# A change to a kernel

A Trainium2 kernel in raw Bass. Each change is traced through the code before it is run; then its result is given, and at the end why.

## The inputs

From the reference program:

~~~python
kernel_name = 'mk_macaron_d1_jaxref_r8_44c463'
~~~

The reference program's inputs, by name, type and shape:

~~~text
L0_attn_x: float32 [8, 256, 128]
L0_attn_w_qkv: float32 [3072, 128]
L0_attn_w_fproj: float32 [64, 32]
L0_attn_b_fproj: float32 [64]
L0_attn_w_out: float32 [128, 1024]
L0_attn_b_out: float32 [128]
L0_ffn_wg: float32 [64, 128]
L0_ffn_shared_w1: float32 [768, 128]
L0_ffn_shared_w2: float32 [128, 384]
L0_ffn_expert_w1: float32 [64, 768, 128]
L0_ffn_expert_w2: float32 [64, 128, 384]
~~~

## The kernel

This version passes the check below. Parts that the changes do not touch are left out, as marked.

~~~python
from contextlib import ExitStack
import numpy as np
import concourse.bass as bass
from concourse import mybir
F32 = mybir.dt.float32
BF16 = mybir.dt.bfloat16
I32 = mybir.dt.int32
U32 = mybir.dt.uint32
ALU = mybir.AluOpType
ACT = mybir.ActivationFunctionType
AX = mybir.AxisListType
P = 128
BATCH, SEQ, DIM = 8, 256, 128
TOKENS = BATCH * SEQ
TILES = TOKENS // P
TPB = SEQ // P
HEADS, DH, FREQS = 16, 64, 16
INNER = HEADS * DH
PAIRS = HEADS // 2
SCALE = DH ** -0.5
EXPERTS, TOPK, FFN, CAPACITY = 64, 8, 384, 160
# ... lines 22 to 26 left out
GT = GE * CAPACITY // P
GW = GE * CAPACITY
STEP_GROUPS = 2
STEP_EXPERTS = STEP_GROUPS * GE
STEPS = EXPERTS // STEP_EXPERTS
# ... lines 32 to 37 stand in the diff
EPS_F32 = float(np.finfo(np.float32).eps)
# ... lines 39 to 45 stand in the diff
        def sb(name, shape, dt=F32):
            return ctx.enter_context(nc.sbuf_tensor(f"{tag}_{name}", shape, dt))
        def sem(name):
            return ctx.enter_context(nc.semaphore(f"{tag}_{name}"))
# ... lines 50 to 56 stand in the diff
        xn_stored = sem("xn_stored")
        with ExitStack() as rctx:
            def rsb(name, shape, dt=F32):
                return rctx.enter_context(nc.sbuf_tensor(f"{tag}_{name}", shape, dt))
            def rsem(name):
                return rctx.enter_context(nc.semaphore(f"{tag}_{name}"))
            xn = rsb("xn", [P, TILES, DIM])
            xnT = rsb("xnT", [P, TOKENS])
            sq = half_shared
            st = rsb("st", [P, 4, TILES])
            pexp = rsb("pexp", [P, TILES])
# ... lines 68 to 95 left out
            dv = rsem("dv")
            sqd = rsem("sqd")
            rstd = rsem("rstd")
            exped = rsem("exped")
            tps = rsem("tps")
# ... lines 101 to 112 left out
            LOGB, RANKB, TRB, HB, OB, INVB = 0, 0, 2, 2, 6, 7
# ... lines 114 to 117 left out
            with nc.Block() as block:
                @block.sync
                def _(sp):
                    sp.dma_start(shsb[:, :], shw).then_inc(w_in, 16)
                    sp.dma_start(wgsb[:, :], wg).then_inc(w_in, 16)
                    for e in range(STEP_EXPERTS):
                        sp.dma_start(ring[:, e, :], wexp[e]).then_inc(w_landed[e], 16)
                    sp.wait_ge(dv, 6)
                    sp.dma_start(xn_dram.rearrange("(t p) d -> p t d", p=P), xn[:, :, :]).then_inc(xn_stored, 16)
                    y0 = ydram.rearrange("(c p r) d -> c p (r d)", p=P, r=TOPK)
                    for c in range(TILES):
                        sp.dma_start(y0[c], zeros[:, :]).then_inc(zeroed, 16)
                    sp.wait_ge(w_in, 32)
                @block.gpsimd
                def _(pool):
                    nc.gpsimd.memset(pexp[:, :], -0.5).then_inc(pconst, 1)
                    nc.gpsimd.memset(pre[:, :, 0:8, :], 0.0).then_inc(pconst, 1)
                    nc.gpsimd.iota(rowc[:, :, :].rearrange("p t k -> p (t k)"), [[1, TILES * TOPK]], base=0,
                                   channel_multiplier=0, allow_small_or_imprecise_dtypes=True).then_inc(pconst, 1)
                    pool.wait_ge(pconst, 1)
                    pool.wait_ge(dv, 5)
                    nc.gpsimd.tensor_tensor(st[:, 3, :], st[:, 2, :], pexp[:, :], ALU.pow).then_inc(rstd, 1)
                    for c in range(FC * BLOCKS):
                        b, f = c // FC, c % FC
                        pool.wait_ge(sh_c, c + 1)
                        nc.gpsimd.tensor_tensor(hid[:, b % 2, f, :], hid[:, b % 2, f, :], sil[:, c % 2, :],
                                                ALU.mult).then_inc(sh_a, 1)
                @block.vector
                def _(v):
                    n = [0]
                    def step(ins):
                        n[0] += 1
                        ins.then_inc(dv, 1)
                        v.wait_ge(dv, n[0])
                    def bc(ap, m):
                        return ap.unsqueeze(2).to_broadcast([P, TILES, m])
# ... lines 154 to 156 left out
                    v.wait_ge(sqd, 1)
                    step(nc.vector.tensor_reduce(st[:, 1, :], sq[:, :, :], AX.X, ALU.add))
                    step(nc.vector.tensor_scalar(st[:, 2, :], st[:, 1, :], 1.0 / DIM, EPS_LN, ALU.mult, ALU.add))
                    v.wait_ge(rstd, 1)
                    step(nc.vector.tensor_tensor(xn[:, :, :], xn[:, :, :], bc(st[:, 3, :], DIM), ALU.mult))
                    for c in range(BLOCKS):
                        v.wait_ge(tps, c + 1)
                        nc.vector.tensor_copy(xnT[:, c * BLK:(c + 1) * BLK], ps[:, TRB + c, :]).then_inc(tsb, 1)
# ... lines 165 to 172 left out
                    for t in range(TILES):
                        last = nc.vector.max(top[:, t, :], gate[:, t, :])
                    step(last)
                    for t in range(TILES):
                        last = nc.vector.max_index(topi[:, t, :], top[:, t, :], gate[:, t, :])
                    step(last)
                    step(nc.vector.tensor_copy(topf[:, :, :], topi[:, :, :]))
                    for t in range(TILES):
                        last = nc.vector.match_replace(work[:, t, :], top[:, t, :], gate[:, t, :], -1.0)
# ... lines 182 to 196 left out
                    for q in range(QUARTERS):
                        v.wait_ge(topr_in, q + 1)
                        last = nc.vector.tensor_tensor(
# ... lines 200 to 226 left out
                    with v.Fori(0, OT) as i:
                        for h in range(2):
# ... lines 229 to 235 left out
                            nc.vector.tensor_tensor(oh_m[:, h, :, :], iota_c[:, :, :], bk(lo_t[:, 1, :, :], COLS),
                                                    ALU.is_equal).then_inc(dv, 1)
                            v.wait_ge(dv, base + t + 1)
                            nc.vector.tensor_tensor(oh_c[:, h, 0:COLS, :], oh_m[:, h, :, :],
                                                    tokp1[:, :].unsqueeze(1).to_broadcast([P, COLS, TOPK]), ALU.mult)
                            nc.vector.tensor_tensor(oh_c[:, h, COLS:, :], oh_m[:, h, :, :],
                                                    bk(rowc[:, bass.ds(t, 1), :], COLS), ALU.mult).then_inc(oh, 1)
# ... lines 243 to 260 left out
                def _(pe):
                    nc.tensor.matmul(ps[:, INVB, 0:2 * COLS], zeros[:, 0:P // 2].bitcast(BF16),
                                     zeros[:, 0:COLS].bitcast(BF16), start=True, stop=True).then_inc(inv, 2)
                    pe.wait_ge(dv, 6)
                    for t in range(TILES):
                        mm = nc.tensor.transpose(ps[:, TRB + t // 4, (t % 4) * P:(t % 4 + 1) * P], xn[:, t, :],
                                                 ident[:, :])
                        if t % 4 == 3:
                            mm.then_inc(tps, 1)
# ... lines 270 to 276 left out
                    def up(c):
                        b, f, h = c // FC, c % FC, c % 2
                        if c == 0:
                            pe.wait_ge(tsb, BLOCKS)
# ... lines 281 to 322 left out
                def _(act):
                    act.wait_ge(dv, 3)
                    nc.scalar.activation(sq[:, :, :], xn[:, :, :], ACT.Square).then_inc(sqd, 1)
                    act.wait_ge(dv, 8)
                    nc.scalar.activation(gate[:, :, :], work[:, :, :], ACT.Exp).then_inc(exped, 1)
                    def repeat(q):
                        act.wait_ge(dv, 14)
                        nc.scalar.copy(
                            topr[:, :, :, :].rearrange("p t k e -> p (t k) e")[:, q * QC:(q + 1) * QC],
                            topf[:, :, :].rearrange("p t k -> p (t k)")[:, q * QC:(q + 1) * QC].unsqueeze(
                                2).to_broadcast([P, QC, EXPERTS])).then_inc(topr_in, 1)
# ... lines 334 to 337 left out
                    act.wait_ge(dv, 4)
                    for c in range(FC * BLOCKS):
# ... lines 340 to 346 left out
                        nc.scalar.copy(hid[:, b % 2, f, :], ps[:, HB + 2 * (c % 2), :]).then_inc(sh_c, 1)
# ... lines 348 to 352 left out
        with ExitStack() as ectx:
            def esb(name, shape, dt=F32):
                return ectx.enter_context(nc.sbuf_tensor(f"{tag}_{name}", shape, dt))
            def esem(name):
                return ectx.enter_context(nc.semaphore(f"{tag}_{name}"))
# ... lines 358 to 366 left out
            passed = esem("passed")
# ... lines 368 to 380 left out
            XB, HB, OB, GB = 0, 2, 6, 7
            with nc.Block() as block:
                @block.sync
                def _(sp):
                    with sp.Fori(1, STEPS) as i:
                        for e in range(STEP_EXPERTS):
                            sp.wait_ge(ob, STEP_EXPERTS * (i - 1) + e + 1)
                            sp.dma_start(ring[:, e, :], wexp[bass.ds(STEP_EXPERTS * i + e, 1), :, :].rearrange(
                                "e p c -> (e p) c")).then_inc(w_landed[e], 16)
                @block.gpsimd
                def _(pool):
                    def gather(i, g):
# ... lines 393 to 395 left out
                        nc.gpsimd.tensor_copy(tk[:, g, :], take[:, bass.ds(G * GT, GT)]).then_inc(tk_in, 1)
                        pool.wait_ge(tk_in, G + 1)
                        pool.sem_inc(passed, 1)
                        for s in range(GT):
                            nc.gpsimd.indirect_dma_start(
                                xg[:, g, s, :], None, xn_dram, bass.IndirectOffsetOnAxis(tk[:, g, s:s + 1], 0),
                                bounds_check=TOKENS - 1, oob_is_err=False).then_inc(got[g], 16)
                    def scatter(i, g):
# ... lines 404 to 406 left out
                        nc.gpsimd.tensor_copy(pt[:, g, :], put[:, bass.ds(G * GT, GT)]).then_inc(pt_in, 1)
                        pool.wait_ge(pt_in, G + 1)
                        pool.wait_ge(og_s, 2 * G + 2)
                        pool.sem_inc(passed, 1)
# ... lines 411 to 431 left out
                def _(pe):
# ... lines 433 to 472 left out
                    def step(i, first, last):
                        for e in range(STEP_EXPERTS):
                            g, r = e // GE, e % GE
                            if r == 2 and not (last and g == SG - 1):
                                turn_in(*((i, g + 1) if g < SG - 1 else (i + 1, 0)))
                            if e < STEP_EXPERTS - 1:
                                up(i, e + 1)
                            elif not last:
                                up(i + 1, 0)
                            down(i, e)
                            if r in (0, 1) and not (first and g == 0):
                                turn_out(*((i, g - 1) if g else (i - 1, SG - 1)), r)
# ... lines 485 to 494 left out
                def _(act):
# ... lines 496 to 515 left out
                    def step(i, first, last):
                        for e in range(STEP_EXPERTS):
                            g, r = e // GE, e % GE
                            if r == 2 and not (last and g == SG - 1):
                                group_in(*((i, g + 1) if g < SG - 1 else (i + 1, 0)))
                            if e < STEP_EXPERTS - 1:
                                silu(i, e + 1)
                            elif not last:
                                silu(i + 1, 0)
                            if r in (0, 1) and not (first and g == 0):
                                group_out(*((i, g - 1) if g else (i - 1, SG - 1)), r)
# ... lines 527 to 536 left out
                def _(v):
                    nc.vector.tensor_tensor(x[:, :, :], x[:, :, :], half_shared[:, :, :], ALU.add)
                    def product(i, e):
# ... lines 540 to 542 left out
                        nc.vector.tensor_tensor(hid[:, e % 2, :], sil[:, e % 2, :],
                                                ps[:, HB + 2 * (e % 2), 0:FC * CAPACITY], ALU.mult).then_inc(ac, 1)
# ... lines 545 to 551 left out
                    def step(i, first, last):
                        for e in range(STEP_EXPERTS):
                            if e < STEP_EXPERTS - 1:
                                product(i, e + 1)
                            elif not last:
                                product(i + 1, 0)
                            output(i, e)
                    product(0, 0)
                    step(0, True, False)
                    step(1, False, False)
# ... lines 562 to 606 stand in the diff
        def sb(name, shape, dt=F32):
            return ctx.enter_context(nc.sbuf_tensor(f"at_{name}", shape, dt))
        def sem(name):
            return ctx.enter_context(nc.semaphore(f"at_{name}"))
        QKW = 2 * P
        wq_sb = sb("wqkv", [P, PAIRS, 3 * P])
        wo_sb = sb("wout", [P, PAIRS, DIM])
        wf_sb = sb("wf", [2 * FREQS, QKW])
        four_sb = sb("four", [2 * FREQS, SEQ])
        bf_sb = sb("bf", [P, QKW])
        bo_sb = sb("bo", [P, DIM])
# ... lines 618 to 693 stand in the diff
        qT = sb("qT", [P, 2, SEQ])
        kT = sb("kT", [P, 2, 2, SEQ])
        nmax = sb("nmax", [P, 2, 2, TPB])
        rsum = sb("rsum", [P, 2, 2, TPB])
        rinv = sb("rinv", [P, 2, 2, TPB])
# ... lines 699 to 705 stand in the diff
        vev, tq = sem("vev"), sem("tq")
        qkev = sem("qkev")
        sc, mx, ex = sem("sc"), sem("mx"), sem("ex")
        rc, pn = sem("rc"), sem("pn")
        pt, pte = sem("pt"), sem("pte")
        pv, oev = sem("pv"), sem("oev")
        op, res, z = sem("op"), sem("res"), sem("z")
        QB, VB, TB, SB, PB, OB = 0, 1, 2, 3, 5, 7
        AHEAD = 3
        def pair(b, p, ahead):
            return (b, p + ahead) if p + ahead < PAIRS else (b + 1, p + ahead - PAIRS)
        def earlier(b, p, back):
# ... lines 718 to 737 stand in the diff
                    pool.wait_ge(fadd, u + 1)
                    nc.gpsimd.tensor_tensor(m1[:, p % 2, :], m1[:, p % 2, :],
                                            fenc[:, :, :].rearrange("p t c -> p (t c)"), ALU.add).then_inc(msum, 1)
                def batch(b, last):
# ... lines 742 to 751 stand in the diff
                batch(0, False)
                with pool.Fori(1, BATCH - 1) as b:
                    batch(b, False)
# ... lines 755 to 761 stand in the diff
                        mm = nc.tensor.matmul(ps[:, QB, t * QKW:(t + 1) * QKW], xs[:, t * P:(t + 1) * P],
# ... lines 763 to 772 stand in the diff
                    after(pe, qkev, u)
                    for half in range(2):
                        for t in range(TPB):
                            mm = nc.tensor.transpose(ps[:, TB, half * SEQ + t * P:half * SEQ + (t + 1) * P],
                                                     m1[:, p % 2, t * QKW + half * P:t * QKW + (half + 1) * P],
# ... lines 778 to 797 left out
                def values(b, p):
                    u = PAIRS * b + p
                    pe.wait_ge(vev, u + 1)
# ... lines 801 to 816 left out
                def batch(b, first, last):
                    for p in range(PAIRS):
                        scores(b, p, 0)
                        scores(b, p, 1)
                        if there(b, p, -1, first, last):
                            turn(*pair(b, p, 1))
                        if there(b, p, 1, first, last):
                            turn_p(*earlier(b, p, 1), 0)
# ... lines 825 to 832 stand in the diff
                            qkv(b + 1, p + AHEAD - PAIRS, xnext)
                        if p == 1 and not first:
                            pe.wait_ge(res, b)
                        if there(b, p, 1, first, last):
# ... lines 837 to 845 stand in the diff
                    batch(b, False, False)
                batch(BATCH - 1, False, True)
                for h in range(2):
                    turn_p(BATCH - 1, PAIRS - 1, h)
                values(BATCH - 1, PAIRS - 1)
                project(BATCH - 1)
            @block.vector
            def _(v):
                def rotate(b, p):
# ... lines 855 to 860 left out
                    nc.vector.tensor_tensor(
                        m2[:, p % 2, :].rearrange("p (h s i) -> p h s i", h=4 * TPB, s=2), q[:, :, ::-1, :],
                        sin[:, :, :].rearrange("p t (h s i) -> p (t h) s i", h=4, s=2), ALU.mult).then_inc(rope, 1)
                def maximum(b, p, h):
                    u = PAIRS * b + p
                    v.wait_ge(sc, 2 * u + h + 1)
                    nc.vector.tensor_reduce(nmax[:, p % 2, h, :], ps[:, SB + h, :].rearrange("p (t k) -> p t k", t=TPB),
                                            AX.X, ALU.max, negate=True).then_inc(mx, 1)
                def normalise(b, p, h):
                    u = PAIRS * b + p
                    v.wait_ge(ex, 2 * u + h + 1)
                    nc.vector.reciprocal(rinv[:, p % 2, h, :], rsum[:, p % 2, h, :]).then_inc(rc, 1)
                    v.wait_ge(rc, 2 * u + h + 1)
                    for t in range(TPB):
# ... lines 875 to 886 stand in the diff
                        maximum(b, p, 0)
                        maximum(b, p, 1)
                        normalise(b, p, 0)
# ... lines 890 to 901 stand in the diff
                def take_v(b, p):
                    u = PAIRS * b + p
                    act.wait_ge(vp, u + 1)
# ... lines 905 to 910 stand in the diff
                    after(act, sc, 2 * (u - 1))
                    nc.scalar.copy(qT[:, p % 2, :], ps[:, TB, 0:SEQ])
                    for h in range(2):
                        r = slice(h * DH, (h + 1) * DH)
                        mm = nc.scalar.copy(kT[r, p % 2, h, :], ps[r, TB, SEQ:])
# ... lines 916 to 925 left out
                def take_p(b, p, h):
# ... lines 927 to 929 left out
                    nc.scalar.copy(pT[:, h, :, :].rearrange("p j q -> p (j q)"), ps[:, PB + h, :]).then_inc(pte, 1)
                def take_o(b, p):
# ... lines 932 to 935 left out
                    nc.scalar.copy(oT[:, p, :], ps[:, OB, 0:SEQ]).then_inc(oev, 1)
                def batch(b, first, last):
                    for p in range(PAIRS):
                        if there(b, p, 2, first, last):
                            take_o(*earlier(b, p, 2))
                        exps(b, p, 0)
                        if there(b, p, -1, first, last):
                            take_qk(*pair(b, p, 1))
# ... lines 944 to 952 stand in the diff
                take_qk(0, 0)
                batch(0, True, False)
                with act.Fori(1, BATCH - 1) as b:
                    batch(b, False, False)
                batch(BATCH - 1, False, True)
# ... lines 958 to 961 left out
def build(nc, t, out):
    with ExitStack() as ctx:
        def sb(name, shape, dt=F32):
            return ctx.enter_context(nc.sbuf_tensor(name, shape, dt))
        ps = ctx.enter_context(nc.psum_tensor("ps", [P, 8, BLK], F32))
        x = sb("x", [P, TILES, DIM])
        ident = sb("ident", [P, P])
# ... lines 969 to 971 left out
        before = sb("before", [P, P], BF16)
# ... lines 973 to 975 left out
        xn_dram = nc.dram_tensor("xn_rows", [TOKENS, DIM], F32, kind="Internal").ap()
        y_dram = [nc.dram_tensor(f"y_rows{i}", [YROWS, DIM], F32, kind="Internal").ap() for i in range(2)]
        x_in = ctx.enter_context(nc.semaphore("x_in"))
        c0 = ctx.enter_context(nc.semaphore("c0"))
        with nc.Block() as block:
            @block.sync
            def _(sp):
                sp.dma_start(x[:, :, :], t["x"].rearrange("(t p) d -> p t d", p=P)).then_inc(x_in, 16)
                sp.wait_ge(x_in, 16)
            @block.vector
            def _(v):
                nc.vector.memset(zeros[:, :], 0.0)
                nc.vector.memset(ones_bf[:, :], 1.0)
            @block.gpsimd
            def _(pool):
                nc.gpsimd.memset(ident[:, :], 1.0).then_inc(c0, 1)
                nc.gpsimd.memset(before[:, :], 1.0).then_inc(c0, 1)
                nc.gpsimd.iota(iota_e[:, :], [[1, EXPERTS]], base=0, channel_multiplier=0,
                               allow_small_or_imprecise_dtypes=True)
                nc.gpsimd.iota(iota_p[:, :, :], [[1, P], [0, TOPK]], base=0, channel_multiplier=0,
                               allow_small_or_imprecise_dtypes=True)
                nc.gpsimd.iota(iota_c[:, :, :], [[1, COLS], [0, TOPK]], base=0, channel_multiplier=0,
                               allow_small_or_imprecise_dtypes=True)
                nc.gpsimd.iota(tokp1[:, :], [[0, TOPK]], base=1, channel_multiplier=1,
                               allow_small_or_imprecise_dtypes=True)
                pool.wait_ge(c0, 2)
                nc.gpsimd.affine_select(out=ident[:, :], in_=ident[:, :], compare_op=ALU.is_equal, fill=0.0, base=0,
                                        pattern=[[-1, P]], channel_multiplier=1)
                nc.gpsimd.affine_select(out=before[:, :], in_=before[:, :], compare_op=ALU.is_gt, fill=0.0, base=0,
# ... lines 1005 to 1014 stand in the diff
    ang = np.repeat(pos * freqs.astype(np.float32), 2, axis=1)
    sin, cos = np.sin(ang), np.cos(ang)
    sign = np.where(np.arange(DH) < DH // 2, -1.0, 1.0).astype(np.float32)
    pf = pos * np.arange(1, FREQS + 1, dtype=np.float32)
    four = np.concatenate([np.sin(pf), np.cos(pf)], axis=1).T
    def tile(a):
        a = a.reshape(TPB, P, DH).transpose(1, 0, 2).astype(np.float32)
        return np.concatenate([np.float32(SCALE) * a] * 2 + [a] * 2, axis=2)
    return tile(cos), tile(sin * sign), np.ascontiguousarray(four).astype(np.float32)
def kernel(L0_attn_x, L0_attn_w_qkv, L0_attn_w_fproj, L0_attn_b_fproj, L0_attn_w_out, L0_attn_b_out, L0_ffn_wg,
# ... lines 1025 to 1031 stand in the diff
    wqkv = np.asarray(L0_attn_w_qkv).reshape(3, PAIRS, P, DIM).transpose(3, 1, 0, 2).reshape(DIM, PAIRS, 3 * P)
    wout = np.asarray(L0_attn_w_out).T.reshape(PAIRS, P, DIM).transpose(1, 0, 2)
    wf = np.asarray(L0_attn_w_fproj).T
    bf = np.asarray(L0_attn_b_fproj)
# ... lines 1036 to 1043 stand in the diff
        "bo": np.broadcast_to(np.asarray(L0_attn_b_out), (P, DIM)),
        "cos": cos, "sin": sin, "four": four,
    }
    arrays = {n: np.ascontiguousarray(a) for n, a in arrays.items()}
    nc = bacc.Bacc("TRN2", target_bir_lowering=False, num_devices=1)
    t = {n: nc.dram_tensor(f"in_{n}", a.shape, mybir.dt.from_np(a.dtype), kind="ExternalInput").ap()
# ... lines 1050 to 1054 left out
~~~

## The check

Each version is built for the chip and then run in the instruction-level simulator with its race detector on. The run must end, and the outputs must be finite and agree with the reference within bounds. A version can fail by a data race, a semaphore race, a deadlock, NaN or inf, wrong values, a read of memory that it has not written, or a refusal by the build. The simulator fills memory that was never written with NaN and refuses most reads of bytes that still belong to an earlier tile.

## Change 1, to the kernel above

~~~diff
--- before.py
+++ after.py
@@ -32,6 +32,7 @@
 BLK = 512
 BLOCKS = TOKENS // BLK
 YROWS = TOKENS * TOPK
+YB = 2
 RANK_CAP = 240.0
 FAR = 32768.0
 EPS_LN = 1e-5
@@ -39,7 +40,7 @@
 def after(eng, sem, count):
     if not isinstance(count, int) or count > 0:
         eng.wait_ge(sem, count)
-def ffn(nc, x, consts, w, ydram, xn_dram, ps, tag, out_dram=None):
+def experts(nc, x, wk, consts, w, ydram, xn_dram, ps, tag):
     wexp, shw, wg = w
     ident, iota_e, iota_p, iota_c, before, ones_bf, tokp1, zeros = consts
     with ExitStack() as ctx:
@@ -50,7 +51,6 @@
         ring = sb("ring", [P, STEP_EXPERTS, WCOLS])
         take = sb("take", [P, COLS], I32)
         put = sb("put", [P, COLS], I32)
-        wk = sb("wk", [P, TILES, TOPK])
         w_landed = [sem(f"w_landed{i}") for i in range(STEP_EXPERTS)]
         half_shared = sb("half_shared", [P, TILES, DIM])
         zeroed = sem("zeroed")
@@ -562,45 +562,38 @@
                     with v.Fori(2, STEPS - 1) as i:
                         step(i, False, False)
                     step(STEPS - 1, False, True)
-        with ExitStack() as cctx:
-            YB = 4
-            yt = cctx.enter_context(nc.sbuf_tensor(f"{tag}_yt", [P, 2, YB, TOPK * DIM], F32))
-            y_in = [cctx.enter_context(nc.semaphore(f"{tag}_y_in{q}")) for q in range(2)]
-            summed = cctx.enter_context(nc.semaphore(f"{tag}_summed"))
-            stored = cctx.enter_context(nc.semaphore(f"{tag}_stored"))
-            ysrc = ydram.rearrange("(c p r) d -> c p (r d)", p=P, r=TOPK)
-            QS = TILES // YB
-            with nc.Block() as block:
-                @block.sync
-                def _(sp):
-                    for q in range(QS):
-                        if q >= 2:
-                            sp.wait_ge(summed, TOPK * (q - 1))
-                        sp.dma_start(yt[:, q % 2, :, :], ysrc[q * YB:(q + 1) * YB].rearrange("c p w -> p c w")
-                                     ).then_inc(y_in[q % 2], 16)
-                    if out_dram is not None:
-                        dst = out_dram.rearrange("(t p) d -> p t d", p=P)
-                        for q in range(QS):
-                            sp.wait_ge(summed, TOPK * (q + 1))
-                            sp.dma_start(dst[:, q * YB:(q + 1) * YB, :], x[:, q * YB:(q + 1) * YB, :]
-                                         ).then_inc(stored, 16)
-                        sp.wait_ge(stored, 16 * QS)
-                @block.vector
-                def _(v):
-                    n = 0
-                    for q in range(QS):
-                        v.wait_ge(y_in[q % 2], 16 * (q // 2 + 1))
-                        for k in range(TOPK):
-                            if k:
-                                v.wait_ge(summed, n)
-                            for j in range(YB):
-                                t = q * YB + j
-                                last = nc.vector.scalar_tensor_tensor(
-                                    x[:, t, :], yt[:, q % 2, j, k * DIM:(k + 1) * DIM], wk[:, t, k:k + 1],
-                                    x[:, t, :], ALU.mult, ALU.add)
-                            n += 1
-                            last.then_inc(summed, 1)
-def attention(nc, x, attn_w, consts, ps):
+def weighted_sum(nc, x, wk, ydram, out_dram):
+    with ExitStack() as ctx:
+        yt = ctx.enter_context(nc.sbuf_tensor("ws_yt", [P, TILES, TOPK * DIM], F32))
+        y_in = [ctx.enter_context(nc.semaphore(f"ws_y_in{q}")) for q in range(TILES // YB)]
+        summed = ctx.enter_context(nc.semaphore("ws_summed"))
+        stored = ctx.enter_context(nc.semaphore("ws_stored"))
+        ysrc = ydram.rearrange("(c p r) d -> p c (r d)", p=P, r=TOPK)
+        dst = out_dram.rearrange("(t p) d -> p t d", p=P)
+        with nc.Block() as block:
+            @block.sync
+            def _(sp):
+                for q in range(TILES // YB):
+                    sp.dma_start(yt[:, q * YB:(q + 1) * YB, :], ysrc[:, q * YB:(q + 1) * YB, :]).then_inc(y_in[q], 16)
+                for q in range(TILES // YB):
+                    sp.wait_ge(summed, TOPK * (q + 1))
+                    sp.dma_start(dst[:, q * YB:(q + 1) * YB, :], x[:, q * YB:(q + 1) * YB, :]).then_inc(stored, 16)
+                sp.wait_ge(stored, 16 * (TILES // YB))
+            @block.vector
+            def _(v):
+                n = 0
+                for q in range(TILES // YB):
+                    v.wait_ge(y_in[q], 16)
+                    for k in range(TOPK):
+                        if k:
+                            v.wait_ge(summed, n)
+                        for t in range(q * YB, (q + 1) * YB):
+                            last = nc.vector.scalar_tensor_tensor(
+                                x[:, t, :], yt[:, t, k * DIM:(k + 1) * DIM], wk[:, t, k:k + 1], x[:, t, :],
+                                ALU.mult, ALU.add)
+                        n += 1
+                        last.then_inc(summed, 1)
+def attention(nc, x, wk, ydram, attn_w, consts, ps):
     wqkv, wout, wf, bf, bo, tabs, four = attn_w
     ident = consts[0]
     with ExitStack() as ctx:
@@ -618,76 +611,14 @@
         cos = sb("cos", [P, TPB, QKW])
         sin = sb("sin", [P, TPB, QKW])
         fenc = sb("fenc", [P, TPB, QKW])
-        xall = sb("xall", [P, TOKENS])
         xcur = sb("xcur", [P, SEQ])
         xnext = sb("xnext", [P, SEQ])
-        loaded = sem("loaded")
-        ready = sem("ready")
-        with ExitStack() as lctx:
-            xn = lctx.enter_context(nc.sbuf_tensor("at_xn", [P, TILES, DIM], F32))
-            sq = lctx.enter_context(nc.sbuf_tensor("at_sq", [P, TILES, DIM], F32))
-            st = lctx.enter_context(nc.sbuf_tensor("at_st", [P, 4, TILES], F32))
-            pexp = lctx.enter_context(nc.sbuf_tensor("at_pexp", [P, TILES], F32))
-            dv, sqd, rstd, tps, fe = (lctx.enter_context(nc.semaphore(f"at_{q}"))
-                                      for q in ("dv", "sqd", "rstd", "tps", "fe"))
-            with nc.Block() as block:
-                @block.sync
-                def _(sp):
-                    for dst, src in ((wq_sb[:, :, :], wqkv), (wo_sb[:, :, :], wout), (wf_sb[:, :], wf),
-                                     (four_sb[:, :], four), (bf_sb[:, :], bf), (bo_sb[:, :], bo),
-                                     (cos[:, :, :], tabs[0]), (sin[:, :, :], tabs[1])):
-                        sp.dma_start(dst, src).then_inc(loaded, 16)
-                    sp.wait_ge(loaded, 128)
-                @block.gpsimd
-                def _(pool):
-                    nc.gpsimd.memset(pexp[:, :], -0.5).then_inc(ready, 1)
-                    pool.wait_ge(ready, 1)
-                    pool.wait_ge(dv, 5)
-                    nc.gpsimd.tensor_tensor(st[:, 3, :], st[:, 2, :], pexp[:, :], ALU.pow).then_inc(rstd, 1)
-                @block.vector
-                def _(v):
-                    n = [0]
-                    def step(ins):
-                        n[0] += 1
-                        ins.then_inc(dv, 1)
-                        v.wait_ge(dv, n[0])
-                    def bc(ap):
-                        return ap.unsqueeze(2).to_broadcast([P, TILES, DIM])
-                    step(nc.vector.tensor_reduce(st[:, 0, :], x[:, :, :], AX.X, ALU.add))
-                    step(nc.vector.tensor_scalar(st[:, 0, :], st[:, 0, :], 1.0 / DIM, None, ALU.mult))
-                    step(nc.vector.tensor_tensor(xn[:, :, :], x[:, :, :], bc(st[:, 0, :]), ALU.subtract))
-                    v.wait_ge(sqd, 1)
-                    step(nc.vector.tensor_reduce(st[:, 1, :], sq[:, :, :], AX.X, ALU.add))
-                    step(nc.vector.tensor_scalar(st[:, 2, :], st[:, 1, :], 1.0 / DIM, EPS_LN, ALU.mult, ALU.add))
-                    v.wait_ge(rstd, 1)
-                    step(nc.vector.tensor_tensor(xn[:, :, :], xn[:, :, :], bc(st[:, 3, :]), ALU.mult))
-                    v.wait_ge(loaded, 128)
-                    nc.vector.tensor_tensor(x[:, :, :], x[:, :, :],
-                                            bo_sb[:, :].unsqueeze(1).to_broadcast([P, TILES, DIM]), ALU.add)
-                    v.wait_ge(fe, 1)
-                    step(nc.vector.tensor_tensor(fenc[:, :, :], ps[:, 0, :].rearrange("p (t c) -> p t c", t=TPB),
-                                                 bf_sb[:, :].unsqueeze(1).to_broadcast([P, TPB, QKW]), ALU.add))
-                    step(nc.vector.tensor_scalar(fenc[:, :, 0:P], fenc[:, :, 0:P], SCALE, None, ALU.mult))
-                    for c in range(BLOCKS):
-                        v.wait_ge(tps, c + 1)
-                        nc.vector.tensor_copy(xall[:, c * BLK:(c + 1) * BLK], ps[:, 2 + c, :])
-                @block.scalar
-                def _(act):
-                    act.wait_ge(dv, 3)
-                    nc.scalar.activation(sq[:, :, :], xn[:, :, :], ACT.Square).then_inc(sqd, 1)
-                @block.tensor
-                def _(pe):
-                    pe.wait_ge(loaded, 128)
-                    for t in range(TPB):
-                        mm = nc.tensor.matmul(ps[:, 0, t * QKW:(t + 1) * QKW], four_sb[:, t * P:(t + 1) * P],
-                                              wf_sb[:, :], start=True, stop=True)
-                    mm.then_inc(fe, 1)
-                    pe.wait_ge(dv, 6)
-                    for t in range(TILES):
-                        mm = nc.tensor.transpose(ps[:, 2 + t // 4, (t % 4) * P:(t % 4 + 1) * P], xn[:, t, :],
-                                                 ident[:, :])
-                        if t % 4 == 3:
-                            mm.then_inc(tps, 1)
+        xn = sb("xn", [P, TPB, DIM])
+        yt = sb("yt", [P, TILES, TOPK * DIM])
+        bst = sb("bst", [P, TPB, 6])
+        mv = sb("mv", [P, TPB, 2])
+        st = sb("st", [P, 2, TPB])
+        pexp = sb("pexp", [P, TPB])
         m1 = sb("m1", [P, 2, TPB * QKW])
         m2 = sb("m2", [P, 2, TPB * QKW])
         vsb = sb("v", [P, PAIRS, TPB, P])
@@ -699,7 +630,11 @@
         prob = sb("prob", [P, 2, 2, TPB, SEQ])
         pT = sb("pT", [P, 2, TPB, SEQ])
         oT = sb("oTh", [P, PAIRS, SEQ])
-        passed = sem("passed")
+        passed, passed_v = sem("passed"), sem("passed_v")
+        loaded, fe, fs, const = sem("loaded"), sem("fe"), sem("fs"), sem("const")
+        y_in, summed = sem("y_in"), sem("summed")
+        bn, agg, var, rstd = sem("bn"), sem("agg"), sem("var"), sem("rstd")
+        xnd, biased, xt = sem("xnd"), sem("biased"), sem("xt")
         xc, xx = sem("xc"), sem("xx")
         qk, vp = sem("qk"), sem("vp")
         rope, fadd, msum = sem("rope"), sem("fadd"), sem("msum")
@@ -718,20 +653,34 @@
             return (b, p - back) if p >= back else (b - 1, p - back + PAIRS)
         def there(b, p, back, first, last):
             return not (first and p - back < 0) and not (last and p - back >= PAIRS)
+        LN_STATS, LN_MEAN, LN_APPLY, LN_BIAS = 0, 1, 2, 3
+        LN_TURN = 3
+        LOADS = 8
         with nc.Block() as block:
+            @block.sync
+            def _(sp):
+                ysrc = ydram.rearrange("(c p r) d -> p c (r d)", p=P, r=TOPK)
+                for b in range(BATCH):
+                    ts = slice(TPB * b, TPB * (b + 1))
+                    sp.dma_start(yt[:, ts, :], ysrc[:, ts, :]).then_inc(y_in, 16)
+                    sp.wait_ge(y_in, 16 * (b + 1))
             @block.gpsimd
             def _(pool):
+                nc.gpsimd.memset(pexp[:, :], -0.5).then_inc(const, 1)
+                pool.wait_ge(const, 1)
                 nc.gpsimd.memset(kT[:, :, :, :], 0.0).then_inc(z, 1)
                 def load_cur(b):
                     after(pool, vp, PAIRS * b)
+                    pool.wait_ge(xx, b + 1)
                     pool.sem_inc(passed, 1)
-                    nc.gpsimd.tensor_copy(xcur[:, :], xall[:, bass.ds(b * SEQ, SEQ)]).then_inc(xc, 1)
-                def load_next(b):
-                    after(pool, vp, PAIRS * (b - 1) + AHEAD)
-                    pool.sem_inc(passed, 1)
-                    nc.gpsimd.tensor_copy(xnext[:, :], xall[:, bass.ds(b * SEQ, SEQ)]).then_inc(xx, 1)
+                    nc.gpsimd.tensor_copy(xcur[:, :], xnext[:, :]).then_inc(xc, 1)
+                def root(b):
+                    pool.wait_ge(var, b + 1)
+                    nc.gpsimd.tensor_tensor(st[:, 1, :], st[:, 0, :], pexp[:, :], ALU.pow).then_inc(rstd, 1)
                 def add(b, p):
                     u = PAIRS * b + p
+                    if isinstance(u, int) and u == 0:
+                        pool.wait_ge(fs, 2)
                     pool.wait_ge(rope, u + 1)
                     nc.gpsimd.tensor_tensor(m1[:, p % 2, :], m1[:, p % 2, :], m2[:, p % 2, :],
                                             ALU.add).then_inc(fadd, 1)
@@ -742,10 +691,11 @@
                     for p in range(PAIRS):
                         if there(b, p, -2, False, last):
                             add(*pair(b, p, 2))
-                        if p == 0 and not last:
-                            load_next(b + 1)
+                        if p == LN_MEAN and not last:
+                            root(b + 1)
                         if p == PAIRS - AHEAD and not last:
                             load_cur(b + 1)
+                root(0)
                 load_cur(0)
                 add(0, 0)
                 add(0, 1)
@@ -755,7 +705,7 @@
                 batch(BATCH - 1, True)
             @block.tensor
             def _(pe):
-                def qkv(b, p, xs):
+                def qkv(b, p, xs, turned=None):
                     u = PAIRS * b + p
                     after(pe, rope, u)
                     for t in range(TPB):
@@ -763,10 +713,18 @@
                                               wq_sb[:, p, 0:QKW], start=True, stop=True)
                     mm.then_inc(qk, 1)
                     after(pe, vev, u)
+                    if p == (AHEAD + LN_TURN) % PAIRS and turned is not None:
+                        pe.wait_ge(xx, turned)
                     for t in range(TPB):
                         mm = nc.tensor.matmul(ps[:, VB, t * P:(t + 1) * P], xs[:, t * P:(t + 1) * P],
                                               wq_sb[:, p, QKW:], start=True, stop=True)
                     mm.then_inc(vp, 1)
+                def turn_x(b, v_taken):
+                    pe.wait_ge(xnd, b + 1)
+                    after(pe, vev, v_taken)
+                    for t in range(TPB):
+                        mm = nc.tensor.transpose(ps[:, VB, SEQ + t * P:SEQ + (t + 1) * P], xn[:, t, :], ident[:, :])
+                    mm.then_inc(xt, 1)
                 def turn(b, p):
                     u = PAIRS * b + p
                     pe.wait_ge(msum, u + 1)
@@ -825,8 +783,10 @@
                             turn_p(*earlier(b, p, 1), 1)
                         if p == 1 and not first:
                             project(b - 1)
+                        if p == LN_TURN and not last:
+                            turn_x(b + 1, PAIRS * b + p + AHEAD)
                         if p + AHEAD < PAIRS:
-                            qkv(b, p + AHEAD, xcur)
+                            qkv(b, p + AHEAD, xcur, None if last else b + 2)
                         elif not last:
                             if p + AHEAD == PAIRS:
                                 pe.wait_ge(xx, b + 1)
@@ -837,9 +797,17 @@
                             values(*earlier(b, p, 1))
                         if p == PAIRS - 1 and not last:
                             pe.wait_ge(xc, b + 2)
+                pe.wait_ge(loaded, 16 * LOADS)
+                for t in range(TPB):
+                    mm = nc.tensor.matmul(ps[:, QB, t * QKW:(t + 1) * QKW], four_sb[:, t * P:(t + 1) * P],
+                                          wf_sb[:, :], start=True, stop=True)
+                mm.then_inc(fe, 1)
+                turn_x(0, 0)
+                pe.wait_ge(fs, 1)
+                pe.wait_ge(xx, 1)
+                for p in range(AHEAD):
+                    qkv(0, p, xnext)
                 pe.wait_ge(xc, 1)
-                for p in range(AHEAD):
-                    qkv(0, p, xcur)
                 turn(0, 0)
                 batch(0, True, False)
                 with pe.Fori(1, BATCH - 1) as b:
@@ -875,12 +843,50 @@
                         mm = nc.vector.tensor_scalar(prob[:, p % 2, h, t, :], prob[:, p % 2, h, t, :],
                                                      rinv[:, p % 2, h, t:t + 1], None, ALU.mult)
                     mm.then_inc(pn, 1)
+                def choice(b, k):
+                    if k == 0:
+                        v.wait_ge(y_in, 16 * (b + 1))
+                    after(v, summed, TOPK * b + k)
+                    for j in range(TPB):
+                        t = bass.ds(TPB * b + j, 1)
+                        mm = nc.vector.scalar_tensor_tensor(
+                            x[:, t, :], yt[:, t, k * DIM:(k + 1) * DIM],
+                            wk[:, t, k:k + 1].rearrange("p a b -> p (a b)"), x[:, t, :], ALU.mult, ALU.add)
+                    mm.then_inc(summed, 1)
+                def stats(b):
+                    v.wait_ge(summed, TOPK * (b + 1))
+                    for j in range(TPB):
+                        mm = nc.vector.bn_stats(bst[:, j, :], x[:, bass.ds(TPB * b + j, 1), :].rearrange(
+                            "p a d -> p (a d)"))
+                    mm.then_inc(bn, 1)
+                def mean(b):
+                    v.wait_ge(bn, b + 1)
+                    v.sem_inc(passed_v, 1)
+                    for j in range(TPB):
+                        mm = nc.vector.bn_aggr(mv[:, j, :], bst[:, j, :])
+                    mm.then_inc(agg, 1)
+                    v.wait_ge(agg, b + 1)
+                    nc.vector.tensor_scalar(st[:, 0, :], mv[:, :, 1], EPS_LN, None, ALU.add).then_inc(var, 1)
+                def apply(b):
+                    v.wait_ge(rstd, b + 1)
+                    after(v, xt, b)
+                    for j in range(TPB):
+                        mm = nc.vector.tensor_scalar(
+                            xn[:, j, :], x[:, bass.ds(TPB * b + j, 1), :].rearrange("p a d -> p (a d)"),
+                            mv[:, j, 0:1], st[:, 1, j:j + 1], ALU.subtract, ALU.mult)
+                    mm.then_inc(xnd, 1)
+                def bias(b):
+                    v.wait_ge(xnd, b + 1)
+                    xs = x[:, bass.ds(TPB * b, TPB), :]
+                    nc.vector.tensor_tensor(xs, xs, bo_sb[:, :].unsqueeze(1).to_broadcast([P, TPB, DIM]),
+                                            ALU.add).then_inc(biased, 1)
                 def residual(b):
+                    v.wait_ge(biased, b + 1)
                     v.wait_ge(op, b + 1)
                     xs = x[:, bass.ds(TPB * b, TPB), :]
                     nc.vector.tensor_tensor(xs, ps[:, OB, 0:SEQ].rearrange("p (t d) -> p t d", t=TPB), xs,
                                             ALU.add).then_inc(res, 1)
-                def batch(b, first, last):
+                def batch(b, first, last, more):
                     for p in range(PAIRS):
                         if there(b, p, -2, first, last):
                             rotate(*pair(b, p, 2))
@@ -890,12 +896,41 @@
                         normalise(b, p, 1)
                         if p == 1 and not first:
                             residual(b - 1)
+                        if more:
+                            choice(b + 2, p)
+                        if not last:
+                            if p == LN_STATS:
+                                stats(b + 1)
+                            if p == LN_MEAN:
+                                mean(b + 1)
+                            if p == LN_APPLY:
+                                apply(b + 1)
+                            if p == LN_BIAS:
+                                bias(b + 1)
+                for k in range(TOPK):
+                    choice(0, k)
+                stats(0)
+                mean(0)
+                for k in range(TOPK // 2):
+                    choice(1, k)
+                apply(0)
+                bias(0)
+                v.wait_ge(fe, 1)
+                v.wait_ge(loaded, 16 * LOADS)
+                nc.vector.tensor_tensor(fenc[:, :, :], ps[:, QB, :].rearrange("p (t c) -> p t c", t=TPB),
+                                        bf_sb[:, :].unsqueeze(1).to_broadcast([P, TPB, QKW]), ALU.add
+                                        ).then_inc(fs, 1)
+                v.wait_ge(fs, 1)
+                nc.vector.tensor_scalar(fenc[:, :, 0:P], fenc[:, :, 0:P], SCALE, None, ALU.mult).then_inc(fs, 1)
+                for k in range(TOPK // 2, TOPK):
+                    choice(1, k)
                 rotate(0, 0)
                 rotate(0, 1)
-                batch(0, True, False)
-                with v.Fori(1, BATCH - 1) as b:
-                    batch(b, False, False)
-                batch(BATCH - 1, False, True)
+                batch(0, True, False, True)
+                with v.Fori(1, BATCH - 2) as b:
+                    batch(b, False, False, True)
+                batch(BATCH - 2, False, False, False)
+                batch(BATCH - 1, False, True, False)
                 residual(BATCH - 1)
             @block.scalar
             def _(act):
@@ -905,6 +940,11 @@
                     after(act, pv, 2 * (u - PAIRS + 1))
                     nc.scalar.copy(vsb[:, p, :, :].rearrange("p t d -> p (t d)"), ps[:, VB, 0:TPB * P]
                                    ).then_inc(vev, 1)
+                def take_x(b):
+                    act.wait_ge(xt, b + 1)
+                    after(act, vp, PAIRS * (b - 1) + AHEAD)
+                    after(act, xc, b)
+                    nc.scalar.copy(xnext[:, :], ps[:, VB, SEQ:]).then_inc(xx, 1)
                 def take_qk(b, p):
                     u = PAIRS * b + p
                     act.wait_ge(tq, u + 1)
@@ -944,9 +984,16 @@
                         if there(b, p, 1, first, last):
                             take_p(*earlier(b, p, 1), 0)
                             take_p(*earlier(b, p, 1), 1)
+                        if p == LN_TURN and not last:
+                            take_x(b + 1)
                         exps(b, p, 1)
                         if there(b, p, -AHEAD, first, last):
                             take_v(*pair(b, p, AHEAD))
+                for dst, src in ((wq_sb[:, :, :], wqkv), (wo_sb[:, :, :], wout), (wf_sb[:, :], wf),
+                                 (four_sb[:, :], four), (bf_sb[:, :], bf), (bo_sb[:, :], bo),
+                                 (cos[:, :, :], tabs[0]), (sin[:, :, :], tabs[1])):
+                    act.dma_start(dst, src).then_inc(loaded, 16)
+                take_x(0)
                 act.wait_ge(z, 1)
                 for p in range(AHEAD):
                     take_v(0, p)
@@ -1005,10 +1052,12 @@
                                         pattern=[[1, P]], channel_multiplier=-1)
         consts = (ident, iota_e, iota_p, iota_c, before, ones_bf, tokp1, zeros)
         fw = (t["wexp"], t["shw"], t["wg"])
-        ffn(nc, x, consts, fw, y_dram[0], xn_dram, ps, "f1")
-        attention(nc, x, (t["wqkv"], t["wout"], t["wf"], t["bf"], t["bo"], (t["cos"], t["sin"]), t["four"]),
-                  consts, ps)
-        ffn(nc, x, consts, fw, y_dram[1], xn_dram, ps, "f2", out_dram=out)
+        wk = sb("wk", [P, TILES, TOPK])
+        experts(nc, x, wk, consts, fw, y_dram[0], xn_dram, ps, "f1")
+        attention(nc, x, wk, y_dram[0],
+                  (t["wqkv"], t["wout"], t["wf"], t["bf"], t["bo"], (t["cos"], t["sin"]), t["four"]), consts, ps)
+        experts(nc, x, wk, consts, fw, y_dram[1], xn_dram, ps, "f2")
+        weighted_sum(nc, x, wk, y_dram[1], out)
 def tables():
     pos = np.arange(SEQ, dtype=np.float32)[:, None]
     freqs = np.float32(10000.0) ** (-np.arange(0, DH, 2, dtype=np.float32) / np.float32(DH))
@@ -1025,7 +1074,7 @@
            L0_ffn_shared_w1, L0_ffn_shared_w2, L0_ffn_expert_w1, L0_ffn_expert_w2):
     import concourse.bacc as bacc
     from concourse.bass_utils import run_bass_kernel_spmd
-    def experts(w1, w2):
+    def joined(w1, w2):
         a = np.asarray(w1).transpose(0, 2, 1)
         b = np.asarray(w2).transpose(0, 2, 1).reshape(-1, FC, P, DIM).transpose(0, 2, 1, 3).reshape(-1, P, FC * DIM)
         return np.ascontiguousarray(np.concatenate([a, b], axis=2))
@@ -1036,8 +1085,8 @@
     cos, sin, four = tables()
     arrays = {
         "x": np.asarray(L0_attn_x).reshape(TOKENS, DIM),
-        "wexp": experts(L0_ffn_expert_w1, L0_ffn_expert_w2),
-        "shw": experts(np.asarray(L0_ffn_shared_w1)[None], np.asarray(L0_ffn_shared_w2)[None])[0],
+        "wexp": joined(L0_ffn_expert_w1, L0_ffn_expert_w2),
+        "shw": joined(np.asarray(L0_ffn_shared_w1)[None], np.asarray(L0_ffn_shared_w2)[None])[0],
         "wg": np.asarray(L0_ffn_wg).T,
         "wqkv": wqkv, "wout": wout,
         "wf": np.concatenate([wf] * 4, axis=1), "bf": np.broadcast_to(np.concatenate([bf] * 4), (P, 4 * DH)),
~~~

### Trace

**Step 1. Hunks, in the diff's order.**
- `YB = 2` becomes a module constant.
- `ffn` becomes `experts`, takes `wk` as an argument and drops `out_dram`. `wk` leaves its SBUF.
- The combine block goes. `weighted_sum` is new: `ws_yt` [P,16,1024], eight `y_in` semaphores, `summed`, `stored`.
- `attention` gains `wk` and `ydram` and loses its preamble block (weight loads, layernorm, bias add, `fenc`, `xall`). It gains `xn`, `yt`, `bst`, `mv`, `st`, `pexp`.
- Semaphores new or declared again: `passed_v`, `loaded`, `fe`, `fs`, `const`, `y_in`, `summed`, `bn`, `agg`, `var`, `rstd`, `xnd`, `biased`, `xt`.
- Sync loads `yt`. Pool: `root`, new `load_cur`, an `fs` wait in `add`. PE: `turn_x` into the upper half of bank `VB`, Fourier matmul into `QB`. Vector: `choice`, `stats`, `mean`, `apply`, `bias`. ACT: weight DMAs, `take_x`.
- `build` allocates `wk` and calls the new functions. The host helper is renamed `joined`.

**Step 2. Space and `wk`.** `yt` takes 16·1024·4 = 65536 B per partition. The printed attention buffers are wq 12288, wo 4096, the small weights and tables about 10 KiB, m1/m2 8192, vsb 8192, kT 4096, prob 8192, pT 4096, oT 8192 and small ones, near 140 KiB in all. `x` adds 8 KiB and the constants some more, so there is room under about 208 KiB. `wk` is live in `build` through every phase. Its writer stands in left-out router lines, in an earlier Block than its reader, under the same argument name.

**Step 3. `weighted_sum`.** Each of eight `y_in` semaphores gets one DMA, and Vector waits for 16. Between choices `v.wait_ge(summed, n)` orders the read-modify-write of `x`. At a new q with k = 0 the tiles are different ones. The store of q waits `summed >= 8(q+1)`, which counts finished choices, and `sp.wait_ge(stored, 128)` ends it. Nothing is missing here.

**Step 4. Sync loads of `yt`.** One semaphore serves eight DMAs, but `sp.wait_ge(y_in, 16 * (b + 1))` stands after each, so no two are in flight on it. `choice(b, 0)` waits the same value. Every batch has its own tile pair in `yt`, so nothing is overwritten.

**Step 5. Layernorm chain and buffer reuse.** `stats(b)` waits `summed >= 8(b+1)`; `mean` waits `bn`, then `agg`; `root` waits `var`; `apply` waits `rstd` and `xt >= b`, which frees `xn`. `bias(b)` waits `xnd`, so `apply`'s reads of `x`, `mv` and `st` have ended before later writes. `bst` is free because `agg` was waited. `residual(b)` waits `biased >= b+1`. All close.

**Step 6. `xnext`, `xcur` and bank `VB`.** In batch b, `take_x(b+1)` waits `xt >= b+2`, `vp >= 8b+3` (the three projections that read `xnext`) and `xc >= b+1` (the Pool copy). `load_cur(b+1)` waits `vp >= 8b+8` and `xx >= b+2`. `turn_x(b+1, 8b+6)` waits `vev >= 8b+6`, so ACT is done with the lower half of `VB`. The following `qkv(b, 6)` satisfies p = 6 and waits `xx >= b+2` before writing `VB`, so PE and ACT do not meet in that bank. For the first trip PE waits `xx >= 1` before `qkv(0, 0, xnext)`.

**Step 7. Can the loop block?** In batch b, ACT's `take_v` at p = 2 brings `vev` to 8b+6 before its own `take_x` at p = 3, so PE's `turn_x` is released. Vector's `apply` at p = 2 needs `root` at Pool's p = 1, which needs `mean` at Vector's p = 1 and the rotation at p = 1, both issued earlier. `choice(b + 2, p)` runs for b = 0 and b = 1..5, reaching batch 7. Preamble: PE waits `loaded`, raises `fe`, and `turn_x(0, 0)` needs `xnd` from `apply(0)`, which does not depend on PE. No cycle appears.

**Step 8. The weight loads: who waits?** The removed preamble had `v.wait_ge(loaded, 128)` directly before the add of `bo_sb` into `x`, and that Block's end covered later users. Now ACT issues eight DMAs, the sixth being `(bo_sb[:, :], bo)`, each `.then_inc(loaded, 16)`. Readers: PE waits `pe.wait_ge(loaded, 16 * LOADS)` = 128 first. Vector's `bf_sb`, and `cos` and `sin` in `rotate(0, 0)`, follow its `v.wait_ge(loaded, 16 * LOADS)`.

Is `bo_sb` covered as well? Its reader is `bias`, and the printed order on Vector is `apply(0)`, `bias(0)`, `v.wait_ge(fe, 1)`, `v.wait_ge(loaded, 16 * LOADS)`. So `bias(0)` is issued before either wait.

**Step 9. Is there an indirect order before `bias(0)`?** Its own wait is `xnd >= 1`, raised by Vector's `apply(0)`. Waits ahead of it: `y_in` 16 and 32 (Sync's DMAs), `summed` (Vector), `bn`, `agg` (Vector), `rstd >= 1` (Pool's `root(0)`, which waits `var` from Vector and `const` from Pool). `after(v, xt, 0)` emits nothing because the count is 0. No link passes through `loaded`, `fe`, PE or ACT.

The y DMAs' completion does not help: the Trainium skill's DMA page says nothing orders DMAs across engines and that the full completion count is the ordering available. The ACT DMA write of `bo_sb` and Vector's read in `bias(0)` are therefore unordered. The loads are also behind 1.5 MiB of `wq_sb`, so late arrival is conceivable, though the slow choices make it likely that the bytes have landed in time.

**Step 10. Remaining `fenc` places.** `fs` goes 1 then 2, with a Vector wait on 1 between the two writes. `add(0, 0)` waits `fs >= 2`. PE's `fs >= 1` protects `QB` before the first `qkv`. These hold.

**Step 11. Weighing.** One fault stands: `bias(0)` reads `bo_sb` with no order against its load. The missing order exists on every schedule, so the race detector should report it. NaN or stale bias values would need the load to be late, which is less certain. The forecast is a data race on `bo_sb`.

Verdict before the run: it fails with a data race (chance of passing: 5 in 100).

### Result

The version failed with a data race.

~~~text
RaceCondition: Single-core race (core 0)
READ(at_bo) without proper synchronization with prior op WRITE(at_bo) that updates at_loaded to 96, but this READ only waited on at_loaded >= 0. The prior op is SDMA packets on HWDGE queue of Activation (qActDynamicHW) engines 0,1,2,3,4,5,6,7,8,9,10,11,12,13,14,15 (#5 on engine 0).
Prior Instruction I-4594 : ACT DMACopy out=[dt.float32@at_bo_set:[[128, 128], [1, 128]]] in=[dt.float32@in_bo_set:[[128, 128], [1, 128]]] queue=qActDynamicHW mode=Copy oob_is_err=True cce_op=AluOpType.bypass single_packet=False ant_dge_precooked=True  update:S[at_loaded]+=16
Current Instruction I-3549 : DVE TensorTensor wait:S[at_xnd]>=1 out=[dt.float32@x_set:[[2048, 128], [1, 256]]] in=[dt.float32@x_set:[[2048, 128], [1, 256]], dt.float32@at_bo_set:[[128, 128], [0, 2], [1, 128]]] op=AluOpType.add  update:S[at_biased]++1
~~~

## Trying a fix

Steps 8 and 9 found this fault. `WRITE(at_bo)` is the sixth weight load, hence `at_loaded` 96; the DVE read with `wait:S[at_xnd]>=1` is `bias(0)`, which had waited on `at_loaded >= 0`. The existing full wait of 128 must precede it.

~~~diff
--- before.py
+++ after.py
@@ -915,7 +915,7 @@
                     choice(1, k)
                 apply(0)
+                v.wait_ge(loaded, 16 * LOADS)
                 bias(0)
                 v.wait_ge(fe, 1)
-                v.wait_ge(loaded, 16 * LOADS)
                 nc.vector.tensor_tensor(fenc[:, :, :], ps[:, QB, :].rearrange("p (t c) -> p t c", t=TPB),
                                         bf_sb[:, :].unsqueeze(1).to_broadcast([P, TPB, QKW]), ALU.add
~~~

All eight loads have landed when `loaded` reaches 128, so `bias(0)` and every later Vector reader of `bo_sb`, `bf_sb`, `cos` and `sin` is ordered. The moved wait depends only on ACT's DMAs, issued before `take_x(0)`, and `apply(0)` still precedes it, so no cycle appears. No count or space changes. The remaining risk is a later fault in the loop that the first report hid; the printed handshakes of the loop appear to close. Chance of passing: 88 in 100.

The patched version passed the check.

The run confirms that the full `loaded` wait ahead of `bias(0)` clears the report and that no later fault shows in the simulator; the patched version was not run on a chip. It cures the fault by moving an existing wait and adds none. It gives up only the overlap of `bias(0)` with the weight loads, of which the overlap with the load of `bo_sb` was the unsafe part.

## Why change 1 failed

The deciding rule comes from the Trainium skill's DMA page: only the full completion count shows that data has landed. Before the change, `v.wait_ge(loaded, 128)` stood directly before the add of `bo_sb`. A chip has the same gap and could add stale bytes; whether the load is ever late there was not run.

The trace in hindsight. The forecast was right, and by the real cause. Steps 8 and 9 decided it: the first found `bias(0)` issued before the `loaded` wait, the second traced every earlier wait and found no path to ACT's loads. The 1.5 MiB of `wq_sb` recounts as 128 · 8 · 384 · 4 = 1572864 bytes.

Step 2 rested partly on left-out lines, for the writer of `wk`. The patched version, which differs only in the moved wait, supports the closures of steps 3 to 7 and 10 in the simulator. Step 9's doubt about late bytes stays open: the message reports missing order, not wrong data.

To carry over. When a preamble block is dissolved into a pipelined one, list each tensor its DMA wait covered and check that on every reading engine the first read still comes after that wait, or after a wait on another semaphore whose increment is itself ordered after the full count. Include reads inside helper functions such as `bias`.
